# A change to a kernel

A Trainium2 kernel in raw Bass. Each change is traced through the code before it is run; then its result is given, and at the end why.

## The inputs

The reference program's inputs, by name, type and shape:

~~~text
L0_attn_a_x: float32 [1, 2048, 256]
L0_attn_a_w_q: float32 [256, 256]
L0_attn_a_w_k: float32 [256, 256]
L0_attn_a_w_v: float32 [256, 256]
L0_attn_a_w_o: float32 [256, 256]
L0_attn_b_weight_qkv: float32 [768, 256]
L0_attn_b_weight_out: float32 [256, 256]
L0_ffn_SU_ug: float32 [256]
L0_ffn_SU_dp: float32 [1024]
L0_ffn_Wscale_ug: float32 [2048]
L0_ffn_Wscale_dp: float32 [256]
L0_ffn_W_up: float32 [1024, 256]
L0_ffn_W_gate: float32 [1024, 256]
L0_ffn_W_down: float32 [256, 1024]
~~~

## The kernel

This version passes the check below. Parts that the changes do not touch are left out, as marked.

~~~python
import concourse.bass as bass
from concourse import mybir
from contextlib import ExitStack
fp32 = mybir.dt.float32
fp32r = mybir.dt.float32r
bf16 = mybir.dt.bfloat16
ALU = mybir.AluOpType
ACT = mybir.ActivationFunctionType
AX = mybir.AxisListType
P = 128
S = 2048
D = 256
KD = D // P
HEADS = 16
DH = D // HEADS
INTER = 1024
KF = INTER // P
CH = 512
NCH = S // CH
TPC = CH // P
TILES = S // P
GH = 4
# ... lines 23 to 26 left out
PARTS = 3
Q_PARTS = (0, 1, 2, 0, 1, 0)
K_PARTS = (2, 1, 0, 1, 0, 0)
Q_RUNS = ((0, 0, 3), (3, 0, 2), (5, 0, 1))
K_RUNS = ((0, 0, 3), (3, 1, 2), (5, 2, 1))
KS = len(Q_PARTS) * DH
KM = KS + 2
VW = DH + 1
STACK_IN = 16 * 2 * len(Q_RUNS)
PASSES = ((0, 0), (0, 1), (1, 0))
def clear(nc, sems):
    nc.all_engine_barrier()
# ... lines 39 to 49 stand in the diff
                nc.gpsimd.memset(ident[:], 0.0).then_inc(filled, 1)
                nc.gpsimd.memset(identb[:], 0.0).then_inc(filled, 1)
                nc.gpsimd.memset(causal[:], 0.0).then_inc(filled, 1)
                nc.gpsimd.memset(ones[:], 1.0).then_inc(filled, 1)
                nc.gpsimd.memset(rootexp[:], -0.5).then_inc(filled, 1)
                pool.wait_ge(filled, 5)
                nc.gpsimd.affine_select(out=ident[:], in_=ident[:], compare_op=ALU.not_equal, fill=1.0, base=0,
                                        pattern=[[-1, P]], channel_multiplier=1).then_inc(ready, 1)
                nc.gpsimd.affine_select(out=identb[:], in_=identb[:], compare_op=ALU.not_equal, fill=1.0, base=0,
# ... lines 59 to 86 stand in the diff
        xin = sb("xin", [P, 2, TPC, D])
        wraw = sb("wraw", [P, 3, KD, D])
        rest = sb("rest", [P, 2, CH])
        xT = [sb(f"xT{i}", [P, KD, CH], fp32r) for i in range(2)]
        wsp = [sb(f"wsp{i}", [P, 3, KD, D], fp32r) for i in range(2)]
        stats = sb("stats1", [P, TPC, 6])
        mv = sb("mv1", [P, TPC, 2])
# ... lines 94 to 134 stand in the diff
                act.wait_ge(g["rest_done"], n + 1)
                nc.scalar.copy(parts[:, n % SLOTS, lie(n, 1), :], rest[:, n % 2, :]).then_inc(g["part2_done"], 1)
            def chunk(act, c):
                act.wait_ge(g["transposed"], c + 1)
                if c:
                    act.wait_ge(g["unit_done"], UNITS * c)
                nc.scalar.copy(xT[0][:], psT[:]).then_inc(g["high_done"], 1)
                for u in range(UNITS):
                    act.wait_ge(g["unit_done"], UNITS * c + u + 1)
                    if u and u <= NU:
                        second_part(act, NU * c + u - 1)
                    if u < NU:
                        n = NU * c + u
                        if n >= SLOTS:
                            act.wait_ge(stored[n % SLOTS], 16 * (n // SLOTS))
                        nc.scalar.copy(parts[:, n % SLOTS, lie(n, 0), :], unit[u][:]).then_inc(g["part1_done"], 1)
                    else:
                        if c == 0:
                            act.wait_ge(g["v_ones"], 1)
                        t = TPC * c + 2 * (u - NU)
                        nc.scalar.copy(v_aug[:, t:t + 2, :, 0:DH],
# ... lines 156 to 170 stand in the diff
                def root(c):
                    pool.wait_ge(g["aggregated"], TPC * (c + 1))
                    nc.gpsimd.tensor_scalar(rstd[:, :, 0], mv[:, :, 1], EPS, None, ALU.add).then_inc(g["eps_added"], 1)
                    pool.wait_ge(g["eps_added"], c + 1)
                    nc.gpsimd.tensor_tensor(rstd[:, :, 1], rstd[:, :, 0], rootexp[:], ALU.pow).then_inc(g["rstd_done"], 1)
                root(0)
                for c in range(NCH):
                    if c + 1 < NCH:
                        root(c + 1)
                    for u in range(NU):
                        n = NU * c + u
                        slot = n % SLOTS
                        pool.wait_ge(g["part2_done"], n + 1)
                        nc.gpsimd.tensor_tensor(parts[:, slot, lie(n, 2), :], rest[:, n % 2, :], parts[:, slot, lie(n, 1), :],
                                                ALU.subtract).then_inc(g["parts_done"], 1)
            @block.vector
            def _(dve):
                def statistics(c):
                    dve.wait_ge(x_in[c % 2], 16 * (c // 2 + 1))
                    if c:
                        dve.wait_ge(g["normed"], TPC * c)
                    for t in range(TPC):
                        nc.vector.bn_stats(stats[:, t, :], xin[:, c % 2, t, :]).then_inc(g["stats_done"], 1)
                    for t in range(TPC):
                        dve.wait_ge(g["stats_done"], TPC * c + t + 1)
                        nc.vector.bn_aggr(mv[:, t, :], stats[:, t, :]).then_inc(g["aggregated"], 1)
                def normalise(c):
                    dve.wait_ge(g["rstd_done"], c + 1)
# ... lines 199 to 213 stand in the diff
                    if c + 1 < NCH:
                        statistics(c + 1)
                    for u in range(NU):
                        n = NU * c + u
                        dve.wait_ge(g["part1_done"], n + 1)
                        if n >= 2:
                            dve.wait_ge(g["parts_done"], n - 1)
                        nc.vector.tensor_tensor(rest[:, n % 2, :], unit[u][:], parts[:, n % SLOTS, lie(n, 0), :],
# ... lines 222 to 227 stand in the diff
                    pe.wait_ge(g["normed"], TPC * (c + 1))
                    if c:
                        pe.wait_ge(g["low_done"], c)
                    for k in range(KD):
                        for t in range(TPC):
                            last = nc.tensor.transpose(psT[:, k, P * t:P * t + P], xin[:, c % 2, t, P * k:P * k + P], ident[:])
                    last.then_inc(g["transposed"], 1)
                transposes(0)
                for c in range(NCH):
                    pe.wait_ge(g["low_done"], c + 1)
                    for u in range(UNITS):
                        if c == 0 and (u == NU or u < NU and u % KD == 0):
                            pe.wait_ge(g["w_low"], u // KD + 1)
                        if c and u < NU:
                            pe.wait_ge(g["rest_done"], NU * (c - 1) + u + 1)
                        if c and u >= NU:
                            pe.wait_ge(g["v_done"], (UNITS - NU) * (c - 1) + u - NU + 1)
                        steps = [(k, a, b) for k in range(KD) for a, b in PASSES]
                        if u < NU:
                            m = u % KD
                            for i, (k, a, b) in enumerate(steps):
                                last = nc.tensor.matmul(unit[u][:], wsp[a][:, u // KD, k, P * m:P * m + P], xT[b][:, k, :],
                                                        start=(i == 0), stop=(i == len(steps) - 1))
                        else:
                            for t in range(2):
                                at = P * (2 * (u - NU) + t)
                                for i, (k, a, b) in enumerate(steps):
                                    last = nc.tensor.matmul(unit[u][:, D * t:D * t + D], xT[a][:, k, at:at + P], wsp[b][:, 2, k, :],
                                                            start=(i == 0), stop=(i == len(steps) - 1))
                        last.then_inc(g["unit_done"], 1)
                    if c + 1 < NCH:
                        transposes(c + 1)
        clear(nc, [*sems.values(), *stored])
ITEMS = [(group, c) for group in range(NG) for c in (range(NCH) if group < NG - 1 else reversed(range(NCH)))]
PIECES = [(i, qb, j, k0, min(CH, P * (qb + 1) - k0)) for i, (_, c) in enumerate(ITEMS)
          for qb in range(TPC * c, TPC * c + TPC) for j in range(GH) for k0 in range(0, P * (qb + 1), CH)]
QUADS = [(i, kb, P * max(0, kb - TPC * c), CH - P * max(0, kb - TPC * c))
         for i, (_, c) in enumerate(ITEMS) for kb in range(TPC * (c + 1))]
LAST_QUAD = {q[0]: n for n, q in enumerate(QUADS)}
LAST_PIECE = {p[0]: n for n, p in enumerate(PIECES)}
FIRST_PIECE = {p[0]: n for n, p in reversed(list(enumerate(PIECES)))}
ST_BANKS = 3
MAX_BANKS = 4
P_SLOTS = 12
ROWS_IN = 16 * 2 * GH
LEAD = 64 * CH
def plan():
    hop, act_wait, act_col, dve_wait, dve_col, rows_in = 200.0, 50.0, 1 / 1.2, 65.0, 1 / 0.96, 3000.0
    work = []
    for n, p in enumerate(PIECES):
# ... lines 278 to 286 left out
    while s < GH * len(QUADS) or work or v < len(QUADS) or turns:
# ... lines 288 to 305 left out
        ready = [k for k in ("T", "R", "S", "M", "V") if k in can and can[k] <= now + 1]
        act_left, dve_left = act - pe, dve - pe
        if ready[0] in "TR":
# ... lines 309 to 349 left out
        elif kind == "V":
            i, _, _, nq = QUADS[v]
            pe += 2 * nq / 1.2 + 60
            if LAST_QUAD[i] == v:
                act = max(act, pe + hop, scaled_at.get(i - 1, 0)) + act_wait + act_col * CH
                read_at[i] = act + hop
                turns.append(i)
            order.append(("V", v))
            v += 1
        else:
            i = turns.pop(0)
            pe += 440
            dve = max(dve, pe + hop) + 700
            scaled_at[i] = dve + hop
# ... lines 364 to 370 stand in the diff
    ident, identb, causal = t["ident"], t["identb"], t["causal"]
    mx = sb("mx", [P, GH, TPC, NCH])
    mtmp = sb("mtmp", [P, GH, TPC])
    mparts = sb("mparts", [P, 2 * GH * TPC], bf16)
    mrow = sb("mrow", [32, P], bf16)
    probs = sb("probs", [P, P_SLOTS, CH])
    oraw = sb("oraw", [P, CH])
    rec = sb("rec", [P, TPC, GH])
    smax = [ctx.enter_context(nc.psum_tensor(f"smax{i}", [P, CH], fp32)) for i in range(MAX_BANKS)]
    st = [ctx.enter_context(nc.psum_tensor(f"st{i}", [P, CH], fp32)) for i in range(ST_BANKS)]
    ops = ctx.enter_context(nc.psum_tensor("ops", [P, CH], fp32))
    names = ["smax_done", "smax_read", "mparts_done", "max_row", "score_done", "exp_done", "masked", "pv_done", "o_read",
             "turned", "inverted", "scaled", "combined", "zeroed"]
    g = {n: ctx.enter_context(nc.semaphore("a_" + n)) for n in names}
    order = plan()
    smax_at = {o: n for n, o in enumerate(o for o in order if o[0] in "MT")}
    st_at = {o: n for n, o in enumerate(o for o in order if o[0] in "SR")}
    frees, exps, divides = [], 0, 0
    for o in st_at:
        if o[0] == "S":
# ... lines 391 to 397 left out
    with nc.Block() as block:
        @block.tensor
        def _(pe):
            pe.wait_ge(g["zeroed"], 1)
            nc.tensor.matmul(ops[:], probs[:, 0, 0:P], probs[:, 0, :], start=True, stop=True)
            for o in order:
                if o[0] in "MT":
# ... lines 405 to 408 left out
                    if o[0] == "M":
                        i, qb, j, k0, nk = PIECES[o[1]]
                        group, c = ITEMS[i]
                        if group == 0 and o[1] == FIRST_PIECE[i]:
                            pe.wait_ge(stacked[c], STACK_IN)
# ... lines 414 to 422 left out
                elif o[0] == "S":
# ... lines 424 to 432 left out
                    nc.tensor.matmul(st[use % ST_BANKS][:, 0:nq], ks[0:KM, head, P * kb:P * kb + P],
                                     qs[0:KM, head, CH * c + q0:CH * c + CH], start=True, stop=True).then_inc(g["score_done"], 1)
# ... lines 435 to 456 left out
        def _(act):
            for o in order:
                if o[0] == "S":
                    _, n, j = o
                    i, kb, q0, nq = QUADS[n]
                    u = GH * n + j
                    act.wait_ge(g["score_done"], u + 1)
                    if u >= P_SLOTS:
                        act.wait_ge(g["pv_done"], u - P_SLOTS + 1)
                    nc.scalar.activation(probs[:, u % P_SLOTS, 0:nq], st[st_at[o] % ST_BANKS][:, 0:nq], ACT.Exp,
                                         scale=DH ** -0.5).then_inc(g["exp_done"], 1)
                elif o[0] == "V" and LAST_QUAD[QUADS[o[1]][0]] == o[1]:
                    i = QUADS[o[1]][0]
                    act.wait_ge(g["pv_done"], GH * (o[1] + 1))
                    if i:
                        act.wait_ge(g["scaled"], i)
                    nc.scalar.copy(oraw[:], ops[:]).then_inc(g["o_read"], 1)
        @block.vector
        def _(dve):
# ... lines 476 to 478 left out
            for o in order:
                if o[0] == "M":
# ... lines 481 to 489 left out
                    if o[1] == LAST_PIECE[i]:
                        dve.wait_ge(g["smax_read"], reads)
                        high = mparts[:, 0:GH * TPC].rearrange("p (j q) -> p j q", j=GH)
                        low = mparts[:, GH * TPC:2 * GH * TPC].rearrange("p (j q) -> p j q", j=GH)
# ... lines 494 to 499 left out
                        nc.vector.tensor_scalar(high, m, -1.0, None, ALU.mult).then_inc(g["combined"], 1)
                        combined += 1
                        dve.wait_ge(g["combined"], combined)
                        nc.vector.scalar_tensor_tensor(out=low, in0=m, scalar=-1.0, in1=high, op0=ALU.mult,
                                                       op1=ALU.subtract).then_inc(g["mparts_done"], 1)
                elif o[0] == "T":
                    n = smax_at[o]
                    dve.wait_ge(g["smax_done"], n + 1)
                    if o[1]:
                        dve.wait_ge(g["max_row"], ROWS_IN * o[1])
                    nc.vector.tensor_copy(mrow[:], smax[n % MAX_BANKS][0:32, 0:P // 2].bitcast(bf16)).then_inc(g["smax_read"], 1)
                    reads += 1
                elif o[0] == "R":
                    i = o[1]
                    group, c = ITEMS[i]
                    sums = st[st_at[o] % ST_BANKS][:].rearrange("p (t j d) -> p t j d", t=TPC, j=GH)
# ... lines 516 to 521 stand in the diff
                    nc.vector.tensor_tensor(dst.rearrange("p t (j d) -> p t j d", j=GH), sums[:, :, :, 0:DH],
                                            rec[:].unsqueeze(3).to_broadcast([P, TPC, GH, DH]), ALU.mult).then_inc(g["scaled"], 1)
        @block.gpsimd
        def _(pool):
            for n, (i, kb, q0, nq) in enumerate(QUADS):
                if diag[n]:
                    for j in range(GH):
                        u = GH * n + j
                        pool.wait_ge(g["exp_done"], u + 1)
                        blk = probs[:, u % P_SLOTS, 0:P]
                        nc.gpsimd.affine_select(out=blk, in_=blk, compare_op=ALU.is_ge, fill=0.0, base=0,
# ... lines 533 to 538 stand in the diff
                    for j in range(GH):
                        row = GH * TPC * r + TPC * j
                        dst = qs[KS + r:KS + r + 1, GH * group + j, CH * c:CH * c + CH]
                        sp.dma_start(dst.rearrange("p (b q) -> p b q", q=P), mrow[row:row + TPC, :]).then_inc(g["max_row"], 16)
            sp.wait_ge(g["max_row"], ROWS_IN * len(ITEMS))
    clear(nc, list(g.values()))
def build_weights(nc, ins, c, w):
    with ExitStack() as ctx:
        def sb(name, shape, dt=fp32):
            return ctx.enter_context(nc.sbuf_tensor(name, shape, dt))
        up = sb("up_raw", [P, 2 * KF, D])
        upT = sb("upT", [P, KD, 2 * INTER])
        down = sb("down_raw", [P, KD, INTER])
        downT = sb("downT", [P, KF, D])
        fly = [sb(f"fly{i}", [P, KF, D]) for i in range(2)]
        wv = sb("wv_raw", [P, KD, D])
        wout = sb("wout_raw", [P, KD, D])
        woutT = sb("woutT", [P, KD, D])
# ... lines 557 to 560 left out
        sdp = sb("sdp", [P, D])
        FULLS = 4
        full = sb("full", [P, FULLS, CH])
        ps = [ctx.enter_context(nc.psum_tensor(f"wps{i}", [P, CH], fp32)) for i in range(8)]
        names = ["in_up", "in_down", "in_attn", "in_small", "in_wo", "neg", "pe_done", "copied", "full", "high", "low", "level", "wo_low"]
        g = {n: ctx.enter_context(nc.semaphore("w_" + n)) for n in names}
# ... lines 567 to 585 left out
        with nc.Block() as block:
            @block.sync
            def _(sp):
                sp.dma_start(up[:, 0:KF, :], ins["W_up"].rearrange("(f p) j -> p f j", p=P)).then_inc(g["in_up"], 16)
                sp.dma_start(up[:, KF:2 * KF, :], ins["W_gate"].rearrange("(f p) j -> p f j", p=P)).then_inc(g["in_up"], 16)
                sp.dma_start(down[:], ins["W_down"].rearrange("(k p) j -> p k j", p=P)).then_inc(g["in_down"], 16)
                sp.dma_start(wv[:], ins["weight_qkv"][2 * D:3 * D, :].rearrange("(k p) j -> p k j", p=P)).then_inc(g["in_attn"], 16)
                sp.dma_start(wout[:], ins["weight_out"].rearrange("(k p) j -> p k j", p=P)).then_inc(g["in_attn"], 16)
                sp.dma_start(w["resid"][:], ins["x"][0].rearrange("(t p) d -> p t d", p=P)).then_inc(w["resid_in"], 16)
            @block.scalar
            def _(act):
                def high_of(m):
                    high = target(m)[0]
                    act.wait_ge(g["full"], m + 1)
                    nc.scalar.copy(high, _like(full[:, m % FULLS, :], high)).then_inc(g["high"], 1)
                with nc.allow_non_contiguous_dma(reason="a column of the vector for each 128-row tile"):
                    act.dma_start(su[:], ins["SU_ug"].rearrange("(k p) -> p k", p=P)).then_inc(g["in_small"], 16)
                    act.dma_start(sud[:], ins["SU_dp"].rearrange("(k p) -> p k", p=P)).then_inc(g["in_small"], 16)
                    act.dma_start(w["gains"][:], ins["Wscale_ug"].rearrange("(k p) -> p k", p=P)).then_inc(g["in_small"], 16)
                act.dma_start(sdp[:], ins["Wscale_dp"].rearrange("(a n) -> a n", a=1).to_broadcast([P, D])).then_inc(g["in_small"], 16)
                act.dma_start(w["wo_raw"][:], ins["w_o"].rearrange("(k p) n -> p k n", p=P)).then_inc(g["in_wo"], 16)
                for n, (kind, a, b) in enumerate(jobs):
                    act.wait_ge(g["pe_done"], n + 1)
                    bank = ps[n % 8]
                    if kind == "tu":
                        nc.scalar.copy(upT[:, b, P * a:P * a + CH], bank[:]).then_inc(g["copied"], 1)
                    elif kind == "td":
                        nc.scalar.copy(downT[:, a:a + 2, :], _like(bank[:], downT[:, a:a + 2, :])).then_inc(g["copied"], 1)
                    elif kind == "to":
                        nc.scalar.copy(woutT[:], _like(bank[:], woutT[:])).then_inc(g["copied"], 1)
                    elif kind == "hd":
                        nc.scalar.copy(fly[0][:, a:a + 2, :], _like(bank[:], fly[0][:, a:a + 2, :])).then_inc(g["copied"], 1)
                    else:
                        high_of(whole.index((kind, a, b)))
                for m in range(len(whole) - KF // 2, len(whole)):
                    high_of(m)
                act.wait_ge(g["in_wo"], 16)
                nc.scalar.copy(w["wo"][0][:], w["wo_raw"][:]).then_inc(g["high"], 1)
# ... lines 624 to 637 left out
                            last = nc.tensor.transpose(bank[:, P * i:P * i + P], up[:, a + i, P * b:P * b + P], c["ident"][:])
# ... lines 639 to 655 left out
                        last = nc.tensor.matmul(bank[:], c["hadamard"][:], downT[:, a:a + 2, :].rearrange("p k n -> p (k n)"),
                                                start=True, stop=True)
# ... lines 658 to 664 left out
            def _(dve):
                nc.vector.tensor_scalar(negh[:], c["hadamard"][:], -1.0, None, ALU.mult).then_inc(g["neg"], 1)
                dve.wait_ge(g["in_small"], 64)
                nc.vector.tensor_scalar(w["gain"][:], w["gains"][:], 1.0 / D ** 0.5, None, ALU.mult).then_inc(g["neg"], 1)
                nc.vector.tensor_scalar(sud32[:], sud[:], 1.0 / INTER ** 0.5, None, ALU.mult).then_inc(g["neg"], 1)
                dve.wait_ge(g["neg"], 3)
                for n, (kind, a, b) in enumerate(jobs):
# ... lines 672 to 675 left out
                    if m >= FULLS:
                        dve.wait_ge(g["low"], m - FULLS + 1)
# ... lines 678 to 683 left out
                src, width, count = 0, 1, 0
                while width < KF:
                    if count:
                        dve.wait_ge(g["level"], count)
                    s = fly[src][:].rearrange("p (a two h) n -> p a two (h n)", two=2, h=width)
                    d = fly[1 - src][:].rearrange("p (a two h) n -> p a two (h n)", two=2, h=width)
                    nc.vector.tensor_tensor(d[:, :, 0, :], s[:, :, 0, :], s[:, :, 1, :], ALU.add).then_inc(g["level"], 1)
                    nc.vector.tensor_tensor(d[:, :, 1, :], s[:, :, 0, :], s[:, :, 1, :], ALU.subtract).then_inc(g["level"], 1)
                    src, width, count = 1 - src, 2 * width, count + 2
# ... lines 693 to 705 left out
            def _(pool):
                for m in range(len(whole)):
                    high, low = target(m)
                    pool.wait_ge(g["high"], m + 1)
                    nc.gpsimd.tensor_tensor(low, _like(full[:, m % FULLS, :], high), high.bitcast(fp32), ALU.subtract)\
                        .then_inc(g["low"], 1)
# ... lines 712 to 717 left out
def build_layers(nc, ctx, ins, out, c, w, o_all, loop):
    def sb(name, shape, dt=fp32):
        return ctx.enter_context(nc.sbuf_tensor(name, shape, dt))
# ... lines 721 to 732 left out
    add = [ctx.enter_context(nc.psum_tensor(f"add{i}", [P, 2, D], fp32)) for i in range(2)]
# ... lines 734 to 762 left out
    assert [e[1] for e in events if e[0] == "norm"] == users and [e[1] for e in events if e[0] == "turn"] == turners
    def body(pair):
# ... lines 765 to 769 left out
        with nc.Block() as block:
            @block.tensor
            def _(pe):
                def turn(n):
# ... lines 774 to 780 left out
                    for k in range(KD):
                        for t in range(TPC):
                            src = xh[:, t, P * k:P * k + P] if n in norm_no else heads[:, i, t, P * k:P * k + P]
                            last = nc.tensor.transpose(psT[:, k, P * t:P * t + P], src, c["ident"][:])
# ... lines 785 to 812 left out
                for e in events:
                    if e[0] == "turn":
                        turn(e[1])
                    elif e[0] == "part":
                        if e[2] == 0 and e[1] in turn_no:
                            pe.wait_ge(g["low"], turn_no[e[1]] + 1)
                        (up_part if work[e[1]][0] == "up" else add_part)(e[1], e[2])
            @block.scalar
            def _(act):
                def high_part(n):
# ... lines 823 to 829 left out
                    nc.scalar.copy(xT[work[n][1]][0][:], psT[:]).then_inc(g["high"], 1)
                def high_mid(n, f):
                    u = KF * up_no[n] + f
                    act.wait_ge(g["prod_done"], u + 1)
                    nc.scalar.copy(mid[work[n][1]][0][:, f, :], prod[:, u % 2, :]).then_inc(g["mid_high"], 1)
                nc.scalar.copy(heads[:, 0, :, :], o_all[:, tiles(0, 0, TPC), :]).then_inc(g["heads_in0"], 1)
# ... lines 836 to 854 left out
            def _(pool):
                nc.gpsimd.tensor_copy(heads[:, 1, :, :], o_all[:, tiles(1, 0, TPC), :]).then_inc(g["heads_in1"], 1)
                for e in events:
                    if e[0] == "norm":
                        k0 = norm_no[e[1]]
                        pool.wait_ge(g["aggregated"], TPC * (k0 + 1))
                        nc.gpsimd.tensor_scalar(rstd[:, :, 0], mv[:, :, 1], EPS, None, ALU.add).then_inc(g["eps_added"], 1)
                        pool.wait_ge(g["eps_added"], k0 + 1)
                        nc.gpsimd.tensor_tensor(rstd[:, :, 1], rstd[:, :, 0], c["rootexp"][:], ALU.pow).then_inc(g["rstd_done"], 1)
                    elif e[0] == "part" and work[e[1]][0] == "up":
                        i, f = work[e[1]][1], e[2]
                        u = KF * up_no[e[1]] + f
                        pool.wait_ge(g["mid_high"], u + 1)
                        nc.gpsimd.tensor_tensor(mid[i][1][:, f, :], prod[:, u % 2, :], mid[i][0][:, f, :].bitcast(fp32),
                                                ALU.subtract).then_inc(g["mid_low"], 1)
            @block.vector
            def _(dve):
                def norm(n):
# ... lines 873 to 876 left out
                    for t in range(TPC):
                        nc.vector.bn_stats(stats[:, t, :], resid[:, tile(i, t), :]).then_inc(g["stats_done"], 1)
                    for t in range(TPC):
                        dve.wait_ge(g["stats_done"], TPC * k0 + t + 1)
                        nc.vector.bn_aggr(mv[:, t, :], stats[:, t, :]).then_inc(g["aggregated"], 1)
                    dve.wait_ge(g["rstd_done"], k0 + 1)
                    if k0:
                        dve.wait_ge(g["transposed"], turn_no[users[k0 - 1]] + 1)
                    for t in range(TPC):
                        nc.vector.tensor_scalar(xh[:, t, :], resid[:, tile(i, t), :], mv[:, t, 0:1],
                                                rstd[:, t, 1:2], ALU.subtract, ALU.mult).then_inc(g["normed"], 1)
                for e in events:
                    if e[0] == "norm":
                        norm(e[1])
                    elif e[0] == "turn":
                        dve.wait_ge(g["high"], turn_no[e[1]] + 1)
                        x = xT[work[e[1]][1]]
                        nc.vector.tensor_tensor(x[1][:], psT[:], x[0][:].bitcast(fp32), ALU.subtract).then_inc(g["low"], 1)
# ... lines 895 to 904 left out
                    else:
# ... lines 906 to 909 left out
                        nc.vector.tensor_tensor(resid[:, at, :], resid[:, at, :], add[r % 2][:], ALU.add).then_inc(g["added"], 1)
            @block.sync
            def _(sp):
                for i in range(PAIR):
                    last = max(a for a in adders if work[a][1] == i)
                    sp.wait_ge(g["added"], ADDS * (add_no[last] + 1))
                    rows = out[0].rearrange("(t p) d -> p t d", p=P)
                    sp.dma_start(rows[:, tiles(i, 0, TPC), :], resid[:, tiles(i, 0, TPC), :]).then_inc(g["stored"], 16)
                sp.wait_ge(g["stored"], 16 * PAIR)
        clear(nc, list(g.values()))
    if loop:
        with nc.Fori(0, NCH // PAIR) as pair:
            body(pair)
    else:
        for pair in range(NCH // PAIR):
            body(pair)
def build(nc, x, w_q, w_k, w_v, w_o, weight_qkv, weight_out, SU_ug, SU_dp, Wscale_ug, Wscale_dp, W_up, W_gate, W_down, out,
          loop_layers=True):
    ins = dict(x=x, w_o=w_o, weight_qkv=weight_qkv, weight_out=weight_out, SU_ug=SU_ug, SU_dp=SU_dp,
               Wscale_ug=Wscale_ug, Wscale_dp=Wscale_dp, W_up=W_up, W_gate=W_gate, W_down=W_down)
    with ExitStack() as ctx:
        def sb(name, shape, dt=fp32, ctx=ctx):
            return ctx.enter_context(nc.sbuf_tensor(name, shape, dt))
        ident = sb("ident", [P, P])
        identb = sb("identb", [P, P], bf16)
        causal = sb("causal", [P, P], bf16)
        hadamard = sb("hadamard", [P, P])
        rootexp = sb("rootexp", [P, TPC])
        o_all = sb("o_all", [P, TILES, D])
        with ExitStack() as attn:
            qs = sb("qs", [KM, HEADS, S], bf16, attn)
# ... lines 941 to 952 stand in the diff
        for name, shape in (("ug", [P, KD, 2 * INTER]), ("dn", [P, KF, D]), ("ab", [P, KD, D]), ("wo", [P, KD, D])):
            w[name] = [sb(f"{name}{i}", shape, fp32r) for i in range(2)]
        build_weights(nc, ins, c, w)
        with nc.Block() as block:
            @block.vector
            def _(dve):
                dve.wait_ge(w["resid_in"], 16)
        build_layers(nc, ctx, ins, out, c, w, o_all, loop_layers)
# ... lines 961 to 963 left out
def kernel(**inputs):
# ... lines 965 to 970 left out
    for name in _INS:
        a = _np.ascontiguousarray(inputs[name])
        arrays[f"in_{name}_dram"] = a
        args.append(nc.dram_tensor(f"in_{name}_dram", a.shape, _mybir.dt.from_np(a.dtype), kind="ExternalInput").ap())
    out = nc.dram_tensor("out_0_dram", (1, S, D), fp32, kind="ExternalOutput").ap()
# ... lines 976 to 978 left out
~~~

## The check

Each version is built for the chip and then run in the instruction-level simulator with its race detector on. The run must end, and the outputs must be finite and agree with the reference within bounds. A version can fail by a data race, a semaphore race, a deadlock, NaN or inf, wrong values, a read of memory that it has not written, or a refusal by the build. The simulator fills memory that was never written with NaN and refuses most reads of bytes that still belong to an earlier tile. The race detector takes semaphore waits and drains, with what follows from them, as order. Queue order serves between TensorE's matmuls and transposes, except in the row-tile case below; on another engine it does not order a compute instruction's write after an earlier compute instruction's read, whatever the distance. It also counts as data races, when nothing orders them, two engines on one PSUM bank and 32-partition quadrant, reads included; two matmuls from different row tiles of one tiling mode into one bank and quadrant; and two Pool instructions in which different Q7 cores both read or both write the same 16 partitions, the cores being counted from each operand's start partition. A wait on an engine's compute instruction covers its earlier compute instructions. Most reads of SBUF or PSUM bytes last written under another tensor's name are refused, padding included.

## Change 1, to the kernel above

~~~diff
--- before.py
+++ after.py
@@ -39,11 +39,10 @@
     for s in sems:
         nc.gpsimd.sem_clear(s)
     nc.all_engine_barrier()
-def build_constants(nc, ident, identb, causal, hadamard, tmp, ones, rootexp):
+def build_constants(nc, ident, identb, causal, ones, rootexp, first_loads):
     with ExitStack() as ctx:
         filled = ctx.enter_context(nc.semaphore("c_filled"))
         ready = ctx.enter_context(nc.semaphore("c_ready"))
-        level = ctx.enter_context(nc.semaphore("c_level"))
         with nc.Block() as block:
             @block.gpsimd
             def _(pool):
@@ -59,28 +58,26 @@
                                         pattern=[[-1, P]], channel_multiplier=1).then_inc(ready, 1)
                 nc.gpsimd.affine_select(out=causal[:], in_=causal[:], compare_op=ALU.is_ge, fill=MASKED, base=0,
                                         pattern=[[-1, P]], channel_multiplier=1).then_inc(ready, 1)
-            @block.vector
-            def _(dve):
-                dve.wait_ge(ready, 1)
-                src, n, width = ident, 0, 1
-                while width < P:
-                    dst = hadamard if src is not hadamard else tmp
-                    a = src[:].rearrange("p (a two h) -> p a two h", two=2, h=width)
-                    b = dst[:].rearrange("p (a two h) -> p a two h", two=2, h=width)
-                    if n:
-                        dve.wait_ge(level, n)
-                    nc.vector.tensor_tensor(b[:, :, 0, :], a[:, :, 0, :], a[:, :, 1, :], ALU.add).then_inc(level, 1)
-                    nc.vector.tensor_tensor(b[:, :, 1, :], a[:, :, 0, :], a[:, :, 1, :], ALU.subtract).then_inc(level, 1)
-                    src, n, width = dst, n + 2, 2 * width
-                assert src is hadamard
-        clear(nc, (filled, ready, level))
-def build_projections(nc, x, w_q, w_k, w_v, ident, rootexp, ones, qs, ks, v_aug, o_all, stacked):
-    NU = 2 * KD
+            @block.sync
+            def _(sp):
+                first_loads()
+        clear(nc, (filled, ready))
+NU = 2 * KD
+SLOTS = 5
+def load_stack(sp, m, qs, ks, scratch, stored, stacked):
+    c, u = divmod(m, NU)
+    for i in range(KD):
+        sp.wait_ge(stored[(m + i) % SLOTS], 16 * ((m + i) // SLOTS + 1))
+    dst, runs = (qs, Q_RUNS) if u < KD else (ks, K_RUNS)
+    for block0, part0, n in runs:
+        sp.dma_start(dst[DH * block0:DH * (block0 + n), :, CH * c:CH * c + CH],
+                     scratch[u // KD, part0:part0 + n, :, CH * c:CH * c + CH]
+                     .rearrange("a (d h) n -> (a d) h n", d=DH)).then_inc(stacked[c], 16)
+def build_projections(nc, x, w_q, w_k, w_v, c0, qs, ks, v_aug, o_all, stacked, stored, scratch):
+    ident, rootexp, ones, hadamard = c0["ident"], c0["rootexp"], c0["ones"], c0["hadamard"]
     UNITS = NU + TPC // 2
-    SLOTS = 5
     lent = o_all[:].rearrange("p t d -> p (t d)")
     parts = lent[:, 0:SLOTS * 3 * CH // 2].bitcast(bf16).rearrange("p (u a n) -> p u a n", u=SLOTS, a=3)
-    scratch = nc.dram_tensor("qk_parts", (2, 3, D, S), bf16).ap()
     with ExitStack() as ctx:
         def sb(name, shape, dt=fp32):
             return ctx.enter_context(nc.sbuf_tensor(name, shape, dt))
@@ -94,41 +91,41 @@
         rstd = sb("rstd1", [P, TPC, 2])
         psT = ctx.enter_context(nc.psum_tensor("psT1", [P, KD, CH], fp32))
         unit = [ctx.enter_context(nc.psum_tensor(f"unit{i}", [P, CH], fp32)) for i in range(UNITS)]
-        names = ["x_in0", "x_in1", "w_in", "w_high", "w_low", "stats_done", "aggregated", "eps_added", "rstd_done",
+        names = ["x_in0", "x_in1", "w_in0", "w_in1", "w_in2", "w_high", "w_low", "stats_done", "aggregated", "eps_added", "rstd_done",
                  "normed", "transposed", "high_done", "low_done", "unit_done", "part1_done", "rest_done",
-                 "part2_done", "parts_done", "v_done", "ones_in", "v_ones"]
+                 "part2_done", "parts_done", "v_done", "ones_in", "v_ones", "level"]
         sems = {n: ctx.enter_context(nc.semaphore("p_" + n)) for n in names}
-        stored = [ctx.enter_context(nc.semaphore(f"p_stored{i}")) for i in range(SLOTS)]
         x_in = (sems["x_in0"], sems["x_in1"])
         g = sems
+        tmp = sb("had_tmp", [P, P])
+        def load_x(engine, c):
+            engine.dma_start(xin[:, c % 2, :, :],
+                             x[0, CH * c:CH * c + CH, :].rearrange("(t p) d -> p t d", p=P)).then_inc(x_in[c % 2], 16)
+        def first_loads():
+            load_x(nc.sync, 0)
+            for n, w in enumerate((w_q, w_k, w_v)):
+                nc.sync.dma_start(wraw[:, n, :, :], w.rearrange("(k p) n -> p k n", p=P)).then_inc(g[f"w_in{n}"], 16)
+            load_x(nc.sync, 1)
+        build_constants(nc, ident, c0["identb"], c0["causal"], ones, rootexp, first_loads)
         with nc.Block() as block:
             @block.sync
             def _(sp):
-                for n, w in enumerate((w_q, w_k, w_v)):
-                    sp.dma_start(wraw[:, n, :, :], w.rearrange("(k p) n -> p k n", p=P)).then_inc(g["w_in"], 16)
                 for r in range(2):
                     sp.dma_start(ks[KS + r:KS + r + 1, :, :].rearrange("p h (b n) -> p (h b) n", n=CH),
                                  ones[64 * r:64 * r + 64, :]).then_inc(g["ones_in"], 16)
-                def stack(m):
-                    c, u = divmod(m, NU)
-                    for i in range(KD):
-                        sp.wait_ge(stored[(m + i) % SLOTS], 16 * ((m + i) // SLOTS + 1))
-                    dst, runs = (qs, Q_RUNS) if u < KD else (ks, K_RUNS)
-                    for block0, part0, n in runs:
-                        sp.dma_start(dst[DH * block0:DH * (block0 + n), :, CH * c:CH * c + CH],
-                                     scratch[u // KD, part0:part0 + n, :, CH * c:CH * c + CH]
-                                     .rearrange("a (d h) n -> (a d) h n", d=DH)).then_inc(stacked[c], 16)
                 for n in range(NU * NCH):
                     if n % KD == 1 and n >= 3:
-                        stack(n - 3)
+                        load_stack(sp, n - 3, qs, ks, scratch, stored, stacked)
                     c, u = divmod(n, NU)
                     sp.wait_ge(g["parts_done"], n + 1)
                     sp.dma_start(scratch[u // KD, :, P * (u % KD):P * (u % KD) + P, CH * c:CH * c + CH].rearrange("a p n -> p a n"),
                                  parts[:, n % SLOTS, :, :]).then_inc(stored[n % SLOTS], 16)
-                stack(NU * NCH - 2)
-                for slot in range(SLOTS):
-                    sp.wait_ge(stored[slot], 16 * len(range(slot, NU * NCH, SLOTS)))
                 sp.wait_ge(g["ones_in"], 32)
+            def weight(n):
+                views = [w[:, n, :, :] for w in (wraw, wsp[0], wsp[1])]
+                if n == 2:
+                    return views
+                return [views[0].rearrange("p k (h d) -> p k d h", d=DH)] + [v.rearrange("p k (d h) -> p k d h", d=DH) for v in views[1:]]
             def lie(n, part):
                 return part if n % NU < KD else PARTS - 1 - part
             def second_part(act, n):
@@ -156,15 +153,15 @@
                                        unit[u][:].rearrange("p (t h d) -> p t h d", t=2, d=DH)).then_inc(g["v_done"], 1)
             @block.scalar
             def _(act):
+                for n in range(3):
+                    raw, high, _ = weight(n)
+                    act.wait_ge(g[f"w_in{n}"], 16)
+                    nc.scalar.copy(high, raw).then_inc(g["w_high"], 1)
                 for c in range(NCH):
-                    if c >= 2:
-                        act.wait_ge(g["transposed"], c - 1)
-                    act.dma_start(xin[:, c % 2, :, :],
-                                  x[0, CH * c:CH * c + CH, :].rearrange("(t p) d -> p t d", p=P)).then_inc(x_in[c % 2], 16)
-                    if c == 0:
-                        continue
-                    chunk(act, c - 1)
-                chunk(act, NCH - 1)
+                    if c + 1 in range(2, NCH):
+                        act.wait_ge(g["transposed"], c)
+                        load_x(act, c + 1)
+                    chunk(act, c)
             @block.gpsimd
             def _(pool):
                 nc.gpsimd.memset(v_aug[:, :, :, DH:VW], 1.0).then_inc(g["v_ones"], 1)
@@ -199,15 +196,27 @@
                     for t in range(TPC):
                         nc.vector.tensor_scalar(xin[:, c % 2, t, :], xin[:, c % 2, t, :], mv[:, t, 0:1],
                                                 rstd[:, t, 1:2], ALU.subtract, ALU.mult).then_inc(g["normed"], 1)
-                statistics(0)
-                normalise(0)
-                dve.wait_ge(g["w_in"], 48)
-                for n in range(3):
-                    raw = wraw[:, n, :, :].rearrange("p k (h d) -> p k d h", d=DH) if n < 2 else wraw[:, n, :, :]
-                    high, low = (w[:, n, :, :].rearrange("p k (d h) -> p k d h", d=DH) if n < 2 else w[:, n, :, :] for w in wsp)
-                    nc.vector.tensor_copy(high, raw).then_inc(g["w_high"], 1)
+                def low_weight(n):
+                    raw, high, low = weight(n)
                     dve.wait_ge(g["w_high"], n + 1)
                     nc.vector.tensor_tensor(low, raw, high.bitcast(fp32), ALU.subtract).then_inc(g["w_low"], 1)
+                def hadamard_levels():
+                    src, n, width = ident, 0, 1
+                    while width < P:
+                        dst = hadamard if src is not hadamard else tmp
+                        a = src[:].rearrange("p (a two h) -> p a two h", two=2, h=width)
+                        b = dst[:].rearrange("p (a two h) -> p a two h", two=2, h=width)
+                        if n:
+                            dve.wait_ge(g["level"], n)
+                        nc.vector.tensor_tensor(b[:, :, 0, :], a[:, :, 0, :], a[:, :, 1, :], ALU.add).then_inc(g["level"], 1)
+                        nc.vector.tensor_tensor(b[:, :, 1, :], a[:, :, 0, :], a[:, :, 1, :], ALU.subtract).then_inc(g["level"], 1)
+                        src, n, width = dst, n + 2, 2 * width
+                    assert src is hadamard
+                statistics(0)
+                low_weight(0)
+                normalise(0)
+                low_weight(1)
+                low_weight(2)
                 for c in range(NCH):
                     dve.wait_ge(g["high_done"], c + 1)
                     nc.vector.tensor_tensor(xT[1][:], psT[:], xT[0][:].bitcast(fp32), ALU.subtract).then_inc(g["low_done"], 1)
@@ -222,6 +231,8 @@
                                                 ALU.subtract).then_inc(g["rest_done"], 1)
                     if c + 1 < NCH:
                         normalise(c + 1)
+                    if c == 1:
+                        hadamard_levels()
             @block.tensor
             def _(pe):
                 def transposes(c):
@@ -364,7 +375,7 @@
             st_free.append(dve + hop)
             order.append(("R", i))
     return order
-def build_attention(nc, ctx, t, stacked):
+def build_attention(nc, ctx, t, stacked, stored, scratch):
     def sb(name, shape, dt=fp32):
         return ctx.enter_context(nc.sbuf_tensor(name, shape, dt))
     qs, ks, v_aug, o_all = t["qs"], t["ks"], t["v_aug"], t["o_all"]
@@ -516,6 +527,9 @@
                     dve.wait_ge(g["turned"], i + 1)
                     if i:
                         dve.wait_ge(g["scaled"], i)
+                    else:
+                        for slot in range(SLOTS):
+                            dve.wait_ge(stored[slot], 16 * len(range(slot, NU * NCH, SLOTS)))
                     nc.vector.reciprocal(rec[:], sums[:, :, :, DH]).then_inc(g["inverted"], 1)
                     dve.wait_ge(g["inverted"], i + 1)
                     dst = o_all[:, TPC * c:TPC * c + TPC, GH * DH * group:GH * DH * group + GH * DH]
@@ -533,6 +547,8 @@
                                                 pattern=[[1, P]], channel_multiplier=-1).then_inc(g["masked"], 1)
         @block.sync
         def _(sp):
+            for m in (NU * NCH - 2 * KD, NU * NCH - KD):
+                load_stack(sp, m, qs, ks, scratch, stored, stacked)
             for i, (group, c) in enumerate(ITEMS):
                 sp.wait_ge(g["smax_read"], smax_at[("T", i)] + 1)
                 for r in range(2):
@@ -941,12 +957,14 @@
             ks = sb("ks", [KM, HEADS, S], bf16, attn)
             v_aug = sb("v_aug", [P, TILES, HEADS, VW], fp32, attn)
             ones = o_all[:, TILES - 1, :].bitcast(bf16)
-            tmp = o_all[:, 0, 0:P]
             stacked = [ctx.enter_context(nc.semaphore(f"stacked{c}")) for c in range(NCH)]
-            build_constants(nc, ident, identb, causal, hadamard, tmp, ones, rootexp)
-            build_projections(nc, x, w_q, w_k, w_v, ident, rootexp, ones, qs, ks, v_aug, o_all, stacked)
+            stored = [ctx.enter_context(nc.semaphore(f"stored{i}")) for i in range(SLOTS)]
+            scratch = nc.dram_tensor("qk_parts", (2, PARTS, D, S), bf16).ap()
+            build_projections(nc, x, w_q, w_k, w_v, dict(ident=ident, identb=identb, causal=causal, hadamard=hadamard,
+                                                         rootexp=rootexp, ones=ones),
+                              qs, ks, v_aug, o_all, stacked, stored, scratch)
             build_attention(nc, attn, dict(qs=qs, ks=ks, v_aug=v_aug, o_all=o_all, ident=ident, identb=identb,
-                                           causal=causal), stacked)
+                                           causal=causal), stacked, stored, scratch)
         c = dict(ident=ident, hadamard=hadamard, rootexp=rootexp)
         w = dict(resid=sb("resid", [P, TILES, D]), gains=sb("gains", [P, 2 * KF]), gain=sb("gain", [P, 2 * KF]),
                  resid_in=ctx.enter_context(nc.semaphore("resid_in")), wo_raw=sb("wo_raw", [P, KD, D]))
~~~

### Trace

1. The hunks, in order.
 - `build_constants` loses `level`, `tmp`, `hadamard` and its vector block. It gains a sync block that calls `first_loads()`.
 - `NU`, `SLOTS` and `load_stack` become module level. `scratch` and `stored` become parameters of `build_projections`.
 - `w_in` splits into `w_in0..2`, and `level` joins the `p_` semaphores. The local `stored` list goes and `had_tmp` [P, P] appears. The first x and weight loads move to SP in the constants block.
 - The projections' sync block drops `stack(NU * NCH - 2)` and the five waits on `stored`.
 - ACT takes the high weight copies and loads only x chunks 2 and 3.
 - DVE gets `low_weight` and `hadamard_levels`.
 - Attention: DVE waits on `stored` before the first `rec`, and SP calls `load_stack` for two values of m.
 - `build` creates `stored` and `scratch`.

2. Constants and first loads. SP issues x(0), three weights and x(1) while Pool fills constants. These land in `xin` and `wraw`, which nothing else writes at that time. `clear(nc, (filled, ready))` touches neither `x_in` nor `w_in`, so DMAs still in flight lose no count. Do Pool's writes of `ident` reach DVE and PE in order? The barriers inside `clear` follow Pool's own instructions, but an engine's issue is not completion. Whether the block's end drains is left open here; that dependence already existed for PE's reads of `ident`. This remains an unseen point, not a finding.

3. Space. In bytes per partition: `o_all` 16384, `qs` and `ks` 131072, `v_aug` 17408, `xin` 8192, `wraw` 6144, `rest` 4096, `xT` 8192, `wsp` 12288, small statistics 160, constants 1552, `had_tmp` 512. The total is 206000. The usable figure is about 208 KiB, so about 6,800 bytes remain. PSUM stays at 2 + 6 banks.

4. Weights. ACT waits `w_in{n}` >= 16 and copies raw to high. DVE runs `dve.wait_ge(g["w_high"], n + 1)` and subtracts. PE waits `w_low` at 1, 2 and 3 for u = 0, 2 and 4. Each weight has its own load semaphore, so one load's partial count cannot stand in for another's. `normalise(0)` sits between `low_weight(0)` and `low_weight(1)`; it needs `rstd_done`, which Pool supplies from `aggregated` alone. No cycle results. ScalarE may read and write SBUF in these shapes, with three free dims (k, d, h).

5. x chunks. At c = 0 there is no load. At c = 1 ACT waits `transposed` >= 1 and loads chunk 2 into slot 0. At c = 2 it waits >= 2 and loads chunk 3 into slot 1. At c = 3, `c + 1 in range(2, NCH)` is false. DVE waits `x_in[0]` at 16 and 32. The second increment is issued only after `transposed` 1, which follows `normed` and so DVE's first wait. SP and ACT sharing this semaphore is therefore ordered.

6. Hadamard. Seven levels alternate `hadamard` and `had_tmp` and end on `hadamard`. Each level waits `level` for both halves of the previous one: 2, 4, up to 12. Level 3 rewrites `hadamard` only after level 2's readers are counted. It closes.

7. Removed waits in the projections' sync block. The loop still runs `load_stack` when `n % KD == 1 and n >= 3`. n = 3 gives m = 0, n = 5 gives m = 2, and n = 15 gives m = 12. For m = 12 the waits are `stored[2]` >= 48 and `stored[3]` >= 48. After that SP stores n = 15 into slot 0, then waits only `ones_in` >= 32, which was met long before.
 Which stores has no engine observed? n = 11 on slot 1 was observed by m = 10, which waits `stored[1]` >= 48. n = 14 on slot 4 should reach 48, but ACT's last wait there is 32. n = 15 on slot 0 should reach 64, but the highest wait is 48. These two DMA completions remain open when SP leaves the block.

8. What follows those open stores? The line `clear(nc, [*sems.values(), *stored])` stands unchanged at the end of `build_projections`; no hunk reaches it, and the offset of +11 holds from the end of the hunk at 222 to the one at 364. `stored` is now the outer list, so the same semaphores are cleared. `clear` does an engine barrier, then `sem_clear`, then a barrier. Does the barrier wait for the DMAs? The Trainium skill's DMA page says the completion semaphore is what orders a DMA, and that roughly 2 µs of fixed cost, mostly the write receipt, precedes its increment. The barrier is among engines and names no DMA. The removed loop `for slot in range(SLOTS): sp.wait_ge(stored[slot], ...)` was what ordered these increments before the clear. So the clears of slots 0 and 4 are unordered with the increments of n = 15 and n = 14. n = 15 was only just issued, so its increments will land after the clear.

9. Attention after that clear. SP begins with m = 12: `stored[2]` >= 16 * (12 // 5 + 1) = 48. Slot 2's three stores (n = 2, 7, 12) were complete before the clear and no later store uses the slot. Its value is 0 for good, so SP stops there. DVE's first "R" waits `stored[0]` >= 64, where at most 16 can arrive after the clear. This is a certain hang, following the clear in time.

10. Is m = 12 also loaded twice? The tuple `(NU * NCH - 2 * KD, NU * NCH - KD)` is (12, 14), and step 7 shows m = 12 issued at n = 15 as well. The second load would write the same `qs` bytes as the first, which nothing waits for, and would add 48 to `stacked[3]`. Its target of 96 could then be met by m = 12 twice with m = 14 missing. SP is stuck before issuing that second load, so this fault is masked.

11. Ranking. Three faults share a root: `stored` must outlive the projections while the old clear still covers it and the old waits are gone. First in time is the clear against in-flight increments on slots 0 and 4, present on every schedule because no wait orders them. Next is the permanent hang on `stored[2]` >= 48, and behind it the duplicate load. A detector that reports the clear as it executes gives a semaphore race. If it stayed silent there, the run would end as a deadlock. The forecast is a semaphore race, with deadlock as the close alternative.

Verdict before the run: it fails with a semaphore race (chance of passing: 2 in 100).

### Result

The version failed with a semaphore race.

~~~text
SemaphoreRace: Pool (I-817) clears semaphore 104:stored0 from 64 to 0 but is not ordered after these increments of it, which may then land after it:
  SP (I-182) (incremented it to 64)
~~~

## Trying a fix

Step 8 found it: I-817 is Pool's clear of `stored0`, I-182 SP's store n = 15, whose completion raises it to 64 unobserved. The clear must follow attention's waits; only that also preserves their counts. Step 10's duplicate load needs the loop bounded.

~~~diff
--- before.py
+++ after.py
@@ -115,5 +115,5 @@
                                  ones[64 * r:64 * r + 64, :]).then_inc(g["ones_in"], 16)
                 for n in range(NU * NCH):
-                    if n % KD == 1 and n >= 3:
+                    if n % KD == 1 and 3 <= n < NU * NCH - 1:
                         load_stack(sp, n - 3, qs, ks, scratch, stored, stacked)
                     c, u = divmod(n, NU)
@@ -269,5 +269,5 @@
                     if c + 1 < NCH:
                         transposes(c + 1)
-        clear(nc, [*sems.values(), *stored])
+        clear(nc, list(sems.values()))
 ITEMS = [(group, c) for group in range(NG) for c in (range(NCH) if group < NG - 1 else reversed(range(NCH)))]
 PIECES = [(i, qb, j, k0, min(CH, P * (qb + 1) - k0)) for i, (_, c) in enumerate(ITEMS)
@@ -558,5 +558,5 @@
                         sp.dma_start(dst.rearrange("p (b q) -> p b q", q=P), mrow[row:row + TPC, :]).then_inc(g["max_row"], 16)
             sp.wait_ge(g["max_row"], ROWS_IN * len(ITEMS))
-    clear(nc, list(g.values()))
+    clear(nc, [*g.values(), *stored])
 def build_weights(nc, ins, c, w):
     with ExitStack() as ctx:
~~~

The counts survive into attention, where DVE waits for 64, 48, 48, 48 and 48 before its first write to `o_all`; the barrier then orders the later clear. Attention alone loads m = 12 and m = 14, so `stacked[3]` ends at exactly 96. Space is unchanged. The remaining risk is a hazard between the late loads and attention's left-out lines, but PE's printed `stacked[c]` wait guards chunk 3, so a pass is likely. Chance of passing: 88 in 100.

The patched version passed the check.

The run confirms that the patched version passes the check; it was not run on a chip. The patch cures the fault. It gives up only SP's earlier issue of the m = 12 load. No hunk was tested alone. "Only that also preserves their counts" is too strong: leaving `stored` out of the first clear already preserves them, so attention's waits do not need the added clear. By the printed lines the double load could also be mended in attention, by leaving `NU * NCH - 2 * KD` out of the tuple and keeping the loop's bound, which would keep that earlier issue; this was not run.

## Why change 1 failed

The deciding rule is the message's own: a clear has to be ordered after the increments it wipes out. The DMA page of the Trainium skill adds that only the full completion count shows that a DMA has landed. Before the change, `stack(NU * NCH - 2)` waited for the last two stores, and the deleted loop waited for every slot again.

A chip would be harmed: attention's SP would wait for ever on a cleared count (not run).

The trace in hindsight. The forecast was right and its cause is the real one. Steps 7 and 8 decided it, by finding the highest observed value of each slot and the unchanged clear.

Step 8 is false at "so its increments will land after the clear": the message shows the value already 64, so they had landed in this run and only "may" land later. Step 8 also credits the removed loop alone with the old order; the removed `stack(NU * NCH - 2)` already waited for the same final counts on slots 4 and 0.

Step 9's hang follows from the code but was not run. Step 10's double load of m = 12 is real by the code, though no run showed it. The patched version lacks it, since `3 <= n < NU * NCH - 1` ends at n = 13, m = 10. Step 11 is false at "Three faults share a root": the double load comes from the loop's unchanged bound, not from the clear, and mending it takes an edit of its own.

Step 2 left a doubt; the patched version's pass settles that doubt for the simulator only. Step 3's 206000 bytes recount correctly.

To carry over. When a change moves completion waits past a semaphore clear into a later stage, check that the clear no longer covers those semaphores, and compare each one's final count with the highest value waited for before the clear.
